# A change to a kernel

A Trainium2 kernel in raw Bass. Each change is traced through the code before it is run; then its result is given, and at the end why.

## The inputs

The reference program's inputs, by name, type and shape:

~~~text
x: float32 [16, 128, 512]
ctx_2048: float32 [16, 128, 512]
L0_xattn_w: float32 [512]
L0_xattn_u: float32 [512]
L0_ffn_gate_w: float32 [8, 512]
L0_ffn_expert_gate_w: float32 [8, 256, 512]
L0_ffn_expert_up_w: float32 [8, 256, 512]
L0_ffn_expert_down_w: float32 [8, 512, 256]
L0_ffn_shared_gate_w: float32 [1024, 512]
L0_ffn_shared_up_w: float32 [1024, 512]
L0_ffn_shared_down_w: float32 [512, 1024]
L0_ffn_shared_expert_gate_w: float32 [1, 512]
~~~

## The kernel

This version passes the check below. Parts that the changes do not touch are left out, as marked.

~~~python
from contextlib import ExitStack
import concourse.bass as bass
from concourse import mybir
F32, F16, I32, U32 = mybir.dt.float32, mybir.dt.float16, mybir.dt.int32, mybir.dt.uint32
ALU, ACT, AX = mybir.AluOpType, mybir.ActivationFunctionType, mybir.AxisListType
ds = bass.ds
P = 128
B, T, H = 16, 128, 512
E, IE, IS, TOPK = 8, 256, 1024, 2
HC = H // P
IC = IE // P
SU = IS // IE
NSLOT = (TOPK * B * T + E * (P - 1)) // P
GUW, DW = HC * 2 * IE, IC * H
UW = GUW + DW
LAG = 2
NX = LAG + 1
NB = 6
SPLIT0 = 1
XS = 1024.0
EPS = 1e-5
RN = E + 1
SHARED, ROUTER = E, E + 1
S_GU, S_D, TANH, KAPPA, YINV = range(5)
HI_LO = [(0, 0), (0, 1), (1, 0)]
WKV0 = E * UW
SH0 = WKV0 + 4 * 2 * H
N_EXP = SU * B
GATHERS = 4
PADS = B * T
LISTS = E * B
XW = H + E
TOP_STEPS, GATE_STEPS, NORM_STEPS, SCALE_STEPS = 5, 1, 4, 10
CONSTS, WKVC = 17, 6
LIST_STEPS, ZEROS, PROBS = 5, 5, 4
def wait_from(eng, sem, value):
    if not (isinstance(value, int) and value <= 0):
        eng.wait_ge(sem, value)
def span(ap, start, n):
    return ap[:, start:start + n] if isinstance(start, int) else ap[:, ds(start, n)]
def rows(dram, t):
    return dram[t * P:(t + 1) * P, :] if isinstance(t, int) else dram[ds(t * P, P), :]
def turns(eng, turn):
    for i in range(SPLIT0):
        turn(i)
    turn(SPLIT0, shared_split=True)
    turn(LAG, j=0, se=0)
    turn(LAG + 1, j=1, se=1, he=0)
    with eng.Fori(LAG + 2, LAG + E - 1) as i:
        turn(i, j=i - LAG, se=i - LAG, he=i - (LAG + 1), le=i - (LAG + 2))
    turn(LAG + E - 1, j=E - 1, he=E - 2, le=E - 3)
    turn(LAG + E, j=E, le=E - 2)
    with eng.Fori(LAG + E + 1, B - 2) as i:
        turn(i, j=i - LAG)
    turn(B - 2, j=B - 2 - LAG)
    turn(B - 1, j=B - 1 - LAG)
class Link:
    def __init__(self, eng, sem):
        self.eng, self.sem, self.n = eng, sem, 0
    def __call__(self, ins):
        self.n += 1
        ins.then_inc(self.sem, 1)
        self.eng.wait_ge(self.sem, self.n)
def build(nc, x, ctx_t, wu, wr, wgu, wd, out):
    ctx = ExitStack()
    with ctx:
        def sb(name, shape, dt=F32):
            return ctx.enter_context(nc.sbuf_tensor(name, shape, dt))
        def bank(name):
            return ctx.enter_context(nc.psum_tensor(name, [P, 512], F32))
        def sems(names):
            return [ctx.enter_context(nc.semaphore(n)) for n in names.split()]
        xn_dram = nc.dram_tensor("xn_rows", (B * T + P, XW), F32).ap()
        ids_dram = nc.dram_tensor("lists", ((LISTS + 1) * P, 1), I32).ap()
        ids_tiles = ids_dram.rearrange("(r p) a -> r (p a)", p=P)
        wall = sb("wall", [P, SH0 + SU * UW])
        wall16 = wall[:, :].bitcast(F16)
        xt = sb("xt", [P, NX * 2 * H], F16)
# ... lines 79 to 100 left out
        posi, toki, listi = sb("posi", [P, TOPK], I32), sb("toki", [P, 1], I32), sb("listi", [P, 1], I32)
        eidi, idsi, wsl = sb("eidi", [P, NSLOT], I32), sb("idsi", [P, NSLOT], I32), sb("wsl", [P, NSLOT])
        idx = [sb(f"idx{i}", [P, 1], I32) for i in range(GATHERS)]
        adx = [sb(f"adx{i}", [P, 1], I32) for i in range(2)]
        iota8, iotaj, iotap = sb("iota8", [P, E]), sb("iotaj", [P, NSLOT]), sb("iotap", [P, 1])
        half_y = sb("half_y", [P, 1])
        def taken(n, at=[0]):
            at[0] += n
            return cb[:, at[0] - n:at[0]]
        r_d, r_sum, r_inv = taken(B * E), taken(B), taken(B)
        r_cnt, r_tiles, r_end, r_off = taken(E).bitcast(I32), taken(E), taken(E), taken(E)
        r_cmp, r_eid, r_row, r_one, r_of = taken(NSLOT * E), taken(NSLOT), taken(E), taken(E), taken(2)
        ids_back, ids_float = yb[0:NSLOT, 0:P].bitcast(I32), yb[0:NSLOT, P:2 * P]
        late = [(B - NB + k) % NB for k in range(NB)]
        xg = [xb[:, k * XW:(k + 1) * XW] for k in late[0:GATHERS]]
        ye = [xb[:, k * XW:k * XW + H] for k in late[GATHERS:]]
        xe = [kb[:, :].bitcast(F16), xnb[:, :].bitcast(F16)]
        KT, YT, XT, LG = bank("KT"), bank("YT"), bank("XT"), bank("LG")
        GU = [bank("GU0"), bank("GU1")]
        HT, DN = bank("HT"), bank("DN")
        small_ld, x_ld, c_ld, e_ld = sems("small_ld x_ld c_ld e_ld")
        sh_ld, sh_lo = sems("sh_ld0 sh_ld1 sh_ld2 sh_ld3"), sems("sh_lo0 sh_lo1 sh_lo2 sh_lo3")
        xn_st, out_st, added = sems("xn_st out_st added")
        consts, tables, tables_act = sems("consts tables tables_act")
        stat1, agg1, norm1, k_rdy, k_t, kp1, exps, v1, v2 = sems(
            "stat1 agg1 norm1 k_rdy k_t kp1 exps v1 v2")
        scans, nd, rcp, ymul, y_rdy, y_t, x1_rdy, stat2, agg2, norm2 = sems(
            "scans nd rcp ymul y_rdy y_t x1_rdy stat2 agg2 norm2")
        xn_rdy, xn_t, x_hi, x_lo, logits, lg_rdy, gate_tanh, top, gated = sems(
            "xn_rdy xn_t x_hi x_lo logits lg_rdy gate_tanh top gated")
        gu, tanh, a1, h_rdy, h_t, h_hi, h_lo, dn, dn_free = sems("gu tanh a1 h_rdy h_t h_hi h_lo dn dn_free")
        sq, sq_sum, sq_red, exponents, scale_step, w_hi, w_ws, w_lo = sems(
            "sq sq_sum sq_red exponents scale_step w_hi w_ws w_lo")
        token, masked, ranked, listed, probs_st, weighed, rt, rt_exp, rt_pos, ids_zero, ids_zst, scattered, ids_ld, ids_f, ids_t, ids_rdy = sems(
            "token masked ranked listed probs_st weighed rt rt_exp rt_pos ids_zero ids_zst scattered ids_ld ids_f ids_t ids_rdy")
        gather = sems("gather0 gather1 gather2 gather3")
        idx_rdy, adx_rdy, g_t, g_hi, g_lo, wr_lo, half_rdy, waited = sems(
            "idx_rdy adx_rdy g_t g_hi g_lo wr_lo half_rdy waited")
        def wkv(t, r, n=1):
            if isinstance(t, int):
                return wall[:, WKV0 + ((t % 2) * 4 + r) * H:WKV0 + ((t % 2) * 4 + r + n) * H]
            return wall[:, ds((t % 2) * (4 * H) + (WKV0 + r * H), n * H)]
        def wkv_chunk(t, r, c):
            off = WKV0 + r * H + c * T
            if isinstance(t, int):
                return wall[:, (t % 2) * 4 * H + off:(t % 2) * 4 * H + off + T]
            return wall[:, ds((t % 2) * (4 * H) + off, T)]
        def part(buf, t):
            return buf[:, (t % 2) * H:(t % 2 + 1) * H] if isinstance(t, int) else buf[:, ds((t % 2) * H, H)]
        def xrow(t):
            return span(xb, (t % NB) * XW, H)
        def xt_row(t, lo):
            return span(xt, (t % NX) * (2 * H) + lo * H, H)
        def split(base, off, n):
            return wall16[:, 2 * base + off:2 * base + off + n] if isinstance(base, int) \
                else wall16[:, ds(base * 2 + off, n)]
        def gate_up(base, lo, c, n=1):
            return split(base, lo * GUW + c * 2 * IE, n * 2 * IE)
        def down(base, lo, c, n=1):
            return split(base, 2 * GUW + lo * DW + c * H, n * H)
        def scale(row, k):
            return span(scl, row * 5 + k, 1)
        def sh_base(s):
            return SH0 + s * UW
        def plain(eng):
            eng.sem_inc(waited, 1)
        block = ctx.enter_context(nc.Block())
        @block.sync
        def _(sp):
            def load_x(t):
                wait_from(sp, out_st, (t - (NB - 1)) * 16)
                plain(sp)
                wait_from(sp, x_ld, t * 16)
                plain(sp)
                sp.dma_start(xrow(t), rows(x, t)).then_inc(x_ld, 16)
            def load_ctx(t):
                wait_from(sp, y_rdy, t - 1)
                plain(sp)
                wait_from(sp, c_ld, t * 16)
                plain(sp)
                sp.dma_start(part(cb, t), rows(ctx_t, t)).then_inc(c_ld, 16)
            def store_xn(t):
                sp.wait_ge(xn_rdy, t + 1)
                plain(sp)
                sp.dma_start(rows(xn_dram, t)[:, 0:H], xnb[:]).then_inc(xn_st, 16)
            def store_sum(j):
                sp.wait_ge(dn_free, j + 1)
                plain(sp)
                wait_from(sp, out_st, j * 16)
                plain(sp)
                sp.dma_start(rows(out, j), xrow(j)).then_inc(out_st, 16)
# ... lines 192 to 205 left out
            load_ctx(0)
            sp.wait_ge(ids_zero, 2)
            sp.dma_start(ids_tiles[0:LISTS, :], xnb[:, 0:P].bitcast(I32)).then_inc(ids_zst, 16)
            sp.dma_start(ids_tiles[LISTS:LISTS + 1, :], xnb[0:1, 0:P].bitcast(I32)).then_inc(ids_zst, 16)
            sp.dma_start(xn_dram[PADS:PADS + P, 0:H], yb[:]).then_inc(ids_zst, 16)
            sp.dma_start(xn_dram[PADS:PADS + P, H:XW], yb[:, 0:E]).then_inc(ids_zst, 16)
            sp.dma_start(out[PADS:PADS + P, :], yb[:]).then_inc(ids_zst, 16)
            for s in range(SU):
                sp.dma_start(span(wall, (4 + s) * UW, GUW), wgu[E + s]).then_inc(sh_ld[s], 16)
# ... lines 215 to 220 left out
            load_expert(1)
            def turn(i, j=None, se=None, he=None, le=None, shared_split=False):
                is_first, is_last = isinstance(i, int) and i == 0, isinstance(i, int) and i == B - 1
                if not is_first and not is_last:
                    load_ctx(i + 1)
                if se is not None and not (isinstance(se, int) and se < 2):
                    load_expert(se)
                if not is_first:
                    store_xn(i - 1)
                if j is not None and not (isinstance(j, int) and j == 0):
                    store_sum(j - 1)
                if not (isinstance(i, int) and (i == 0 or i >= B - 2)):
                    load_x(i + 2)
            turns(sp, turn)
            store_xn(B - 1)
            sp.wait_ge(y_rdy, B)
            load_expert(E - 1)
            store_sum(B - LAG - 1)
            sp.wait_ge(rt, PROBS)
            sp.dma_start(xn_dram[0:PADS, H:XW].rearrange("(t p) e -> p t e", p=P),
                         r_d.rearrange("p (t e) -> p t e", e=E)).then_inc(probs_st, 16)
            for j in range(B - LAG, B - 1):
                store_sum(j)
            store_sum(B - 1)
# ... lines 245 to 247 left out
        def _(pool):
            link = Link(pool, consts)
            pool.memset(yb[:], 0.0).then_inc(ids_zero, 1)
            pool.iota(xnb[:, 0:P].bitcast(I32), [[1, P]], base=PADS, channel_multiplier=0).then_inc(ids_zero, 1)
            for buf in (ssq, ssqe, scf, sci):
                link(pool.memset(buf[:], 0))
# ... lines 254 to 269 left out
            def norm(t, k, stats_rdy, steps, used):
                pool.wait_ge(stats_rdy, t + 1)
                wait_from(pool, used, t)
                plain(pool)
                nc.gpsimd.tensor_scalar(nrm[:, k, 0:1], mv[:, k, 1:2], EPS, None, ALU.add).then_inc(steps, 1)
                nc.gpsimd.tensor_scalar(nrm[:, k, 1:2], mv[:, k, 0:1], -1.0, None, ALU.mult).then_inc(steps, 1)
                pool.wait_ge(steps, t * NORM_STEPS + 2)
                nc.gpsimd.tensor_tensor(nrm[:, k, 2:3], nrm[:, k, 0:1], mhalf[:], ALU.pow).then_inc(steps, 1)
                pool.wait_ge(steps, t * NORM_STEPS + 3)
                nc.gpsimd.tensor_tensor(nrm[:, k, 3:4], nrm[:, k, 1:2], nrm[:, k, 2:3], ALU.mult).then_inc(steps, 1)
            def first_product(t):
                pool.wait_ge(c_ld, t * 16 + 16)
                pool.wait_ge(exps, t + 1)
                nc.gpsimd.tensor_tensor(wkv(t, 1), wkv(t, 0), part(cb, t), ALU.mult).then_inc(v1, 1)
            def second_product(t):
                nc.gpsimd.tensor_tensor(wkv(t, 3), wkv(t, 2), part(cb, t), ALU.mult).then_inc(v2, 1)
            def expert_lo(e, k):
                raw = (e + 1) * UW + k * (GUW // 2)
                hi, lo = (gate_up(e * UW, q, 0, HC) if k < 2 else down(e * UW, q, 0, IC) for q in range(2))
                if k == 0:
                    pool.wait_ge(w_ws, e * 3 + 3)
                if k < 2:
                    half = GUW // 2
                    hi, lo = split(e * UW, k * half, half), split(e * UW, GUW + k * half, half)
                ins = nc.gpsimd.tensor_tensor(lo, span(wall, raw, GUW // 2), hi, ALU.subtract)
                if k == 2:
                    ins.then_inc(w_lo, 1)
            def scales(k, row):
                base = 0 if isinstance(k, int) and k == 0 else k * SCALE_STEPS + 1
                TS, n = nc.gpsimd.tensor_scalar, 0
                def step(ins, wait=True):
                    nonlocal n
                    n += 1
                    ins.then_inc(scale_step, 1)
                    if wait:
                        pool.wait_ge(scale_step, base + n)
                        plain(pool)
                pool.wait_ge(exponents, k * 3 + 3)
                plain(pool)
                field = [scf[:, 4 + f:5 + f] for f in range(5)]
                e_gu, e_d, h_gu, h_d, tmp = (scf[:, c:c + 1] for c in (0, 1, 2, 3, 9))
                step(TS(scf[:, 0:4], sci[:, 0:4], 1.0, None, ALU.mult))
                step(TS(scf[:, 4:6], scf[:, 2:4], -1.0, 205.0, ALU.mult, ALU.add), False)
                step(TS(field[TANH], h_gu, 38.0, None, ALU.add), False)
                step(TS(tmp, h_gu, 2.0, 83.0, ALU.mult, ALU.add), False)
                step(TS(field[YINV], e_gu, -84.0, None, ALU.add))
                step(nc.gpsimd.tensor_tensor(field[KAPPA], tmp, e_gu, ALU.subtract), False)
                step(nc.gpsimd.tensor_tensor(field[YINV], field[YINV], h_d, ALU.add))
                step(TS(field[YINV], field[YINV], 0.0, 254.0, ALU.max, ALU.min))
                step(TS(sci[:, 4:9], scf[:, 4:9], float(1 << 23), None, ALU.mult))
                step(pool.tensor_copy(span(scl, row * 5, 5).bitcast(I32), sci[:, 4:9]))
                assert n == SCALE_STEPS
            norm(0, 0, agg1, norm1, k_rdy)
            def scatter(t):
                if isinstance(t, int) and t == 0:
                    pool.wait_ge(ids_zst, ZEROS * 16)
                else:
                    pool.wait_ge(scattered, t * (TOPK * 16))
                    plain(pool)
                    pool.tensor_scalar(toki[:], toki[:], P, None, ALU.add).then_inc(token, 1)
                    pool.wait_ge(token, t)
                    plain(pool)
                pool.wait_ge(listed, t * LIST_STEPS + LIST_STEPS)
                plain(pool)
                for k in range(TOPK):
                    pool.indirect_dma_start(ids_dram, bass.IndirectOffsetOnAxis(ap=posi[:, k:k + 1], axis=0),
                                            toki[:], None).then_inc(scattered, 16)
            scales(0, ROUTER)
            nc.gpsimd.tensor_scalar(scale(ROUTER, YINV), scale(ROUTER, TANH), 2.0, None,
                                    ALU.mult).then_inc(scale_step, 1)
            def turn(i, j=None, se=None, he=None, le=None, shared_split=False):
                if not (isinstance(i, int) and i == B - 1):
                    norm(i + 1, 0, agg1, norm1, k_rdy)
                first_product(i)
                if not (isinstance(i, int) and i == 0):
                    norm(i - 1, 1, agg2, norm2, xn_rdy)
                second_product(i)
                if le is not None:
                    for k in range(3):
                        expert_lo(le, k)
                if se is not None:
                    scales(se + 2, se)
                if not (isinstance(i, int) and i < 3):
                    scatter(i - 3)
                if shared_split:
                    scales(1, SHARED)
            turns(pool, turn)
            norm(B - 1, 1, agg2, norm2, xn_rdy)
            for t in range(B - 3, B):
                scatter(t)
            scales(E + 1, E - 1)
            pool.wait_ge(scattered, TOPK * B * 16)
            pool.wait_ge(rt_pos, 2)
            pool.indirect_dma_start(ids_back, None, ids_tiles,
                                    bass.IndirectOffsetOnAxis(ap=listi[0:NSLOT, 0:1], axis=0)).then_inc(ids_ld, 16)
            pool.wait_ge(ids_rdy, 1)
            pool.wait_ge(xn_st, 16 * B)
            pool.wait_ge(probs_st, 16)
            pool.wait_ge(out_st, 16 * (B - 2))
            def gather_tile(j, r):
                if not isinstance(j, int):
                    pool.wait_ge(gather[r], (j - r) // GATHERS * 16)
                elif j >= GATHERS:
                    pool.wait_ge(gather[r], j // GATHERS * 16)
                pool.tensor_copy(idx[r][:], span(idsi, j, 1)).then_inc(idx_rdy, 1)
                wait_from(pool, weighed, j - GATHERS + 1)
                plain(pool)
                pool.wait_ge(idx_rdy, j + 1)
                plain(pool)
                pool.indirect_dma_start(xg[r], None, xn_dram, bass.IndirectOffsetOnAxis(ap=idx[r][:, 0:1], axis=0)
                                        ).then_inc(gather[r], 16)
            def add_rows(j, r):
                wait_from(pool, added, j * 16)
                plain(pool)
                pool.tensor_copy(adx[r][:], span(idsi, j, 1)).then_inc(adx_rdy, 1)
                pool.wait_ge(dn_free, j + (B + 1))
                plain(pool)
                pool.wait_ge(adx_rdy, j + 1)
# ... lines 388 to 393 left out
            for j in range(GATHERS + 1, 2 * GATHERS):
                gather_tile(j, j % GATHERS)
                add_rows(j - (GATHERS + 1), (j + 1) % 2)
            with pool.Fori(2, (NSLOT - GATHERS) // GATHERS + 1) as m:
                for r in range(GATHERS):
                    gather_tile(m * GATHERS + r, r)
# ... lines 400 to 406 left out
        def _(act):
            def square(src, junk, n, out1):
                nc.scalar.activation(junk, src, ACT.Square, accum_out=out1).then_inc(sq, 1)
# ... lines 410 to 415 left out
            def first_norm(t):
                act.wait_ge(norm1, (t + 1) * NORM_STEPS)
                wait_from(act, k_t, t)
                plain(act)
                nc.scalar.activation(kb[:], xrow(t), ACT.Identity, bias=nrm[:, 0, 3:4],
                                     scale=nrm[:, 0, 2:3]).then_inc(k_rdy, 1)
            def second_norm(t):
                act.wait_ge(norm2, (t + 1) * NORM_STEPS)
                wait_from(act, xn_t, t)
                wait_from(act, xn_st, 16 * t)
                if isinstance(t, int) and t == 0:
                    act.wait_ge(ids_zst, ZEROS * 16)
                plain(act)
                nc.scalar.activation(xnb[:], xrow(t), ACT.Identity, bias=nrm[:, 1, 3:4],
                                     scale=nrm[:, 1, 2:3]).then_inc(xn_rdy, 1)
            def both_exps(t):
                act.wait_ge(kp1, t + 1)
                wait_from(act, ymul, t - 1)
                plain(act)
                for c in range(HC):
                    nc.scalar.activation(wkv_chunk(t, 2, c), wkv_chunk(t, 1, c), ACT.Exp, bias=wkvc[:, 4, c:c + 1])
                nc.scalar.activation(wkv(t, 0), wkv(t, 1), ACT.Exp).then_inc(exps, 1)
            def act_hi(t):
                act.wait_ge(xn_t, t + 1)
                if not isinstance(t, int) or t >= NX:
                    act.wait_ge(gu, (t - NX + 1) * SU)
                plain(act)
                nc.scalar.activation(xt_row(t, 0), XT[:], ACT.Copy, scale=XS).then_inc(x_hi, 1)
# ... lines 444 to 450 left out
            def unit_tanh(n, par, row):
                act.wait_ge(gu, n + 1)
                wait_from(act, h_rdy, n - 1)
                plain(act)
                nc.scalar.activation(th[par][:], GU[par][:, 0:IE], ACT.Tanh, scale=scale(row, TANH)).then_inc(tanh, 1)
            def unit_hi(n, par):
                act.wait_ge(h_t, n + 1)
                wait_from(act, dn, n - 1)
                nc.scalar.activation(hx[par][:, 0:IE], HT[:, 0:IE], ACT.Copy).then_inc(h_hi, 1)
            def shared_square(s):
                act.wait_ge(sh_ld[s], 32)
                wait_from(act, sq_sum, 1)
                raw = (4 + s) * UW
                square(span(wall, raw, GUW), span(wall, sh_base(s), GUW), GUW, ssq[:, s:s + 1])
                square(span(wall, raw + GUW, DW), span(wall, sh_base(s) + GUW, DW), DW, ssq[:, SU + s:SU + s + 1])
# ... lines 466 to 472 left out
            def expert_square(e, k):
                if k == 0:
                    act.wait_ge(e_ld, (e + 1) * 32)
                    plain(act)
                    act.wait_ge(sq_sum, e + 2)
                act.wait_ge(sq, e * 3 + (2 * SU + 1 + k))
                plain(act)
                n = GUW // 2
                square(span(wall, (e + 1) * UW + k * n, n), junk[:], n, ssqe[:, (0, 2, 1)[k]:(0, 2, 1)[k] + 1])
            def expert_piece(e, k):
                half = GUW // 2
                raw = span(wall, (e + 1) * UW + k % 3 * half, half)
                if k == 0:
                    act.wait_ge(scale_step, e * SCALE_STEPS + (3 * SCALE_STEPS + 1))
                    plain(act)
                    wait_from(act, w_lo, e)
                    plain(act)
                if k < 3:
                    hi = split(e * UW, k * half, half) if k < 2 else down(e * UW, 0, 0, IC)
                    nc.scalar.activation(hi, raw, ACT.Copy, scale=scale(e, S_GU if k < 2 else S_D)).then_inc(w_hi, 1)
                else:
                    act.wait_ge(w_hi, e * 3 + (2 * SU + 2 + k - 3))
                    plain(act)
                    nc.scalar.activation(raw, raw, ACT.Copy, scale=scale(e, S_GU if k < 5 else S_D)).then_inc(w_ws, 1)
            first_norm(0)
            act.wait_ge(scale_step, SCALE_STEPS + 1)
            nc.scalar.activation(wr_hl[:, 0, :], wr_raw[:], ACT.Copy, scale=scale(ROUTER, S_GU)).then_inc(w_hi, 1)
            shared_square(0)
            def turn(i, j=None, se=None, he=None, le=None, shared_split=False):
                is_first, is_last = isinstance(i, int) and i == 0, isinstance(i, int) and i == B - 1
                n = None if j is None else j * SU
                def square_(k):
                    if se is not None:
                        expert_square(se, k)
                def piece(k):
                    if he is not None:
                        expert_piece(he, k)
                both_exps(i)
                if is_first:
                    shared_square(1)
                    shared_square(2)
                if n is not None and not (isinstance(j, int) and j == 0):
                    unit_hi(n - 1, 1)
                square_(0)
                if n is not None:
                    unit_tanh(n, 0, SHARED)
                if not is_first:
                    second_norm(i - 1)
                square_(1)
                if n is not None:
                    unit_hi(n, 0)
                square_(2)
                if n is not None:
                    unit_tanh(n + 1, 1, SHARED)
                if not (isinstance(i, int) and i < 2):
                    router_out(i - 2)
                if not is_first:
                    act_hi(i - 1)
                if not is_last:
                    first_norm(i + 1)
                if n is not None:
                    unit_hi(n + 1, 1)
                    piece(0)
                    unit_tanh(n + 2, 0, SHARED)
                piece(1)
                piece(2)
                if n is not None:
                    unit_hi(n + 2, 0)
                    piece(3)
                    unit_tanh(n + 3, 1, SHARED)
                piece(4)
                piece(5)
                if is_first:
                    shared_square(3)
                if shared_split:
                    for s in range(SU):
                        shared_hi(s)
            turns(act, turn)
            def shared_tile(j, beside=lambda u: None):
                n = SU * j
                unit_hi(n - 1, 1)
                for u in range(SU):
                    unit_tanh(n + u, u % 2, SHARED)
                    beside(u)
                    if u < SU - 1:
                        unit_hi(n + u, u % 2)
            def last_of_mix(u):
                if u == 0:
                    second_norm(B - 1)
                if u == 1:
                    router_out(B - 2)
                    act_hi(B - 1)
                if u == 2:
                    router_out(B - 1)
                if u == 3:
                    expert_square(E - 1, 0)
                    expert_square(E - 1, 1)
            def last_expert(u):
                if u == 1:
                    expert_piece(E - 1, 0)
                if u == 2:
                    expert_piece(E - 1, 1)
                    expert_piece(E - 1, 2)
            shared_tile(B - LAG, last_of_mix)
            act.wait_ge(rt, 1)
            nc.scalar.activation(r_d, r_d, ACT.Exp).then_inc(rt_exp, 1)
            expert_square(E - 1, 2)
            shared_tile(B - LAG + 1, last_expert)
            def gathered_hi(j, r):
                act.wait_ge(g_t, j + 1)
                wait_from(act, gu, N_EXP + j - 1)
                nc.scalar.activation(xe[r][:, 0:H], XT[:], ACT.Copy, scale=XS).then_inc(g_hi, 1)
            def expert_unit(j, r, ahead=True):
                e = act.value_load(span(eidi[0:1, :], j, 1), min_val=0, max_val=E - 1)
                if ahead:
                    gathered_hi(j + 1, 1 - r)
                unit_hi(N_EXP + j - 1, (N_EXP + 1 + r) % 2)
                unit_tanh(N_EXP + j, (N_EXP + r) % 2, e)
            act.wait_ge(rt_pos, 2)
            gathered_hi(0, 0)
            expert_unit(0, 0)
            with act.Fori(0, (NSLOT - 3) // 2) as m:
                expert_unit(m * 2 + 1, 1)
                expert_unit(m * 2 + 2, 0)
            expert_unit(NSLOT - 2, 1)
            expert_unit(NSLOT - 1, 0, ahead=False)
            unit_hi(N_EXP + NSLOT - 1, 0)
        @block.tensor
        def _(pe):
            def transposes(dst, src, n, done):
                for c in range(n):
                    ins = nc.tensor.transpose(dst[:, c * P:(c + 1) * P], src[:, c * P:(c + 1) * P], ident[:])
                ins.then_inc(done, 1)
            def keys_t(t):
                pe.wait_ge(k_rdy, t + 1)
                wait_from(pe, kp1, t)
                transposes(KT, kb, HC, k_t)
            def y_back(t):
                pe.wait_ge(y_rdy, t + 1)
                wait_from(pe, x1_rdy, t)
                transposes(YT, yb, HC, y_t)
            def xn_t_(t):
                pe.wait_ge(xn_rdy, t + 1)
                wait_from(pe, x_lo, t)
                transposes(XT, xnb, HC, xn_t)
# ... lines 618 to 638 left out
            def ranks(t):
                pe.wait_ge(masked, t * 2 + 2)
                pe.wait_ge(lg_rdy, t + 2 if not isinstance(t, int) else min(t + 2, B))
                nc.tensor.matmul(LG[:, 16:16 + E], tri[:], mask[:], start=True, stop=True)
                nc.tensor.matmul(LG[:, 16 + E:16 + 2 * E], ones[:], mask[:], start=True, stop=True).then_inc(ranked, 1)
            def products(par, lhs, base, first, last):
                for m in range(first, last):
# ... lines 646 to 649 left out
            def hidden_t(n, par):
                pe.wait_ge(h_rdy, n + 1)
                wait_from(pe, h_lo, n)
                transposes(HT, hb[par], IC, h_t)
# ... lines 654 to 673 left out
            def shared_down(j, u):
                return sh_base(u), u == 0, u == SU - 1, j
# ... lines 676 to 689 left out
            keys_t(0)
            def turn(i, j=None, se=None, he=None, le=None, shared_split=False):
                is_first, is_last = isinstance(i, int) and i == 0, isinstance(i, int) and i == B - 1
                if j is None:
                    if not is_first:
                        xn_t_(i - 1)
                    keys_t(i + 1)
                    y_back(i)
                    if is_first:
                        sum_squares(1, 2 * SU + 1, 0)
                else:
                    def beside(u):
                        if u == 0:
                            if not (isinstance(i, int) and i < 4):
                                pe.wait_ge(listed, (i - 4) * LIST_STEPS + 2)
                            router(i - 2, E + 1 if se is None else i + (2 - LAG))
                        if u == 1:
                            xn_t_(i - 1)
                        if u == 2 and not (isinstance(i, int) and i < 3):
                            ranks(i - 3)
                        if u == 2 and se is not None:
                            sum_squares(se + 2, se * 3 + (2 * SU + 4), i - 1)
                    shared_units(j, beside)
                    if not is_last:
                        keys_t(i + 1)
                    y_back(i)
            turns(pe, turn)
            def last_of_mix(u):
                if u == 0:
                    pe.wait_ge(listed, (B - 4) * LIST_STEPS + 2)
                    router(B - 2, E + 1)
                if u == 1:
                    xn_t_(B - 1)
                    ranks(B - 3)
                if u == 2:
                    pe.wait_ge(listed, (B - 3) * LIST_STEPS + 2)
                    router(B - 1)
                    ranks(B - 2)
                if u == 3:
                    pe.wait_ge(listed, (B - 2) * LIST_STEPS + 2)
                    ranks(B - 1)
            def last_steps(u):
                if u == 0:
                    pe.wait_ge(listed, (B - 1) * LIST_STEPS + 2)
                    sum_squares(1 + E, 2 * SU + 1 + 3 * E, B)
                if u == 2:
                    pe.wait_ge(ids_f, 1)
                    nc.tensor.transpose(KT[:, 0:NSLOT], ids_float, ident[0:NSLOT, 0:NSLOT]).then_inc(ids_t, 1)
            shared_units(B - LAG, last_of_mix)
            shared_units(B - LAG + 1, last_steps)
            def gathered_t(j, r):
                pe.wait_ge(gather[r], 16 * (j // GATHERS + 1) if isinstance(j, int)
                           else ((j - r) // GATHERS) * 16 + 16)
                wait_from(pe, g_lo, j)
                transposes(XT, xg[r], HC, g_t)
            def expert_of(j):
                return pe.value_load(span(eidi[0:1, :], j, 1), min_val=0, max_val=E - 1) * UW
# ... lines 747 to 755 left out
            pe.wait_ge(w_lo, E)
            pe.wait_ge(rt_pos, 2)
            gathered_t(0, 0)
            for j in range(GATHERS):
                expert_unit(j, j)
            with pe.Fori(1, (NSLOT - GATHERS) // GATHERS + 1) as m:
                for r in range(GATHERS):
                    expert_unit(m * GATHERS + r, r)
# ... lines 764 to 770 left out
        def _(dve):
            TT, STT = nc.vector.tensor_tensor, nc.vector.scalar_tensor_tensor
            def grid(ap):
                return ap.rearrange("p (c t) -> p c t", t=T)
            def keys(t):
                dve.wait_ge(k_t, t + 1)
                wait_from(dve, ymul, t - 1)
                TT(wkv(t, 1), KT[:], growth[:], ALU.subtract).then_inc(kp1, 1)
            def scan_e(t):
                dve.wait_ge(c_ld, t * 16 + 16)
                dve.wait_ge(v1, t + 1)
                nc.vector.tensor_tensor_scan(wkv(t, 0), decay[:], wkv(t, 0), 0.0, ALU.mult, ALU.add).then_inc(scans, 1)
            def scan_ev(t):
                nc.vector.tensor_tensor_scan(wkv(t, 1), decay[:], wkv(t, 1), 0.0, ALU.mult, ALU.add).then_inc(scans, 1)
            def add_now(t):
                dve.wait_ge(scans, t * 2 + 2)
                dve.wait_ge(v2, t + 1)
                now, before = grid(wkv(t, 2, 2))[:, :, 1:T], grid(wkv(t, 0, 2))[:, :, 0:T - 1]
                TT(now, now, before, ALU.add).then_inc(nd, 1)
            def reciprocals(t, first, n):
                if first == 0:
                    dve.wait_ge(nd, t + 1)
                for c in range(first, first + n):
                    a = wkv_chunk(t, 2, c)
                    nc.vector.reciprocal(a, a).then_inc(rcp, 1)
            def quotient(t):
                dve.wait_ge(rcp, t * HC + HC)
                wait_from(dve, y_t, t)
                if isinstance(t, int) and t == 0:
                    dve.wait_ge(ids_zst, ZEROS * 16)
                TT(yb[:], wkv(t, 3), wkv(t, 2), ALU.mult).then_inc(ymul, 1)
                dve.wait_ge(ymul, t + 1)
                nc.vector.tensor_scalar(grid(yb[:])[:, :, 0:1], grid(part(cb, t))[:, :, 0:1], 1.0, None,
                                        ALU.mult).then_inc(y_rdy, 1)
            def read_row(t, k, stat):
                plain(dve)
                nc.vector.bn_stats(st6[:, k, :], xrow(t)).then_inc(stat, 1)
            def mean_var(t, k, stat, agg, used):
                dve.wait_ge(stat, t + 1)
                wait_from(dve, used, t * NORM_STEPS)
                plain(dve)
                nc.vector.bn_aggr(mv[:, k, :], st6[:, k, :]).then_inc(agg, 1)
# ... lines 813 to 825 left out
            def act_lo(t):
                dve.wait_ge(x_hi, t + 1)
                STT(xt_row(t, 1), XT[:], XS, xt_row(t, 0), ALU.mult, ALU.subtract).then_inc(x_lo, 1)
            def small_steps(t=None, l=None, k=None):
                TS, base = nc.vector.tensor_scalar, None if l is None else l * LIST_STEPS
                if t is not None:
                    dve.wait_ge(lg_rdy, t + 1)
                    plain(dve)
                    nc.vector.max(mx8[:], lgt[:, 0:E]).then_inc(top, 1)
                if k is not None:
                    if not isinstance(k, int) or k > 0:
                        dve.wait_ge(scale_step, k * SCALE_STEPS + 1)
                        plain(dve)
                    dve.wait_ge(sq_sum, k + 1)
                    plain(dve)
                    if isinstance(k, int) and k == 1:
                        ins = nc.vector.tensor_reduce(scw[:], LG[:, 0:2 * SU].rearrange("p (a s) -> p a s", s=SU),
                                                      AX.X, ALU.max)
                    else:
                        ins = nc.vector.tensor_copy(scw[:], LG[:, 0:2])
                    ins.then_inc(sq_red, 1)
                if l is not None:
                    dve.wait_ge(ranked, l + 1)
                    TT(pos[:], counts[:], LG[:, 16:16 + E], ALU.add).then_inc(listed, 1)
                if t is not None:
                    dve.wait_ge(top, t * TOP_STEPS + 1)
                    plain(dve)
                    nc.vector.max_index(ix8[:], mx8[:], lgt[:, 0:E]).then_inc(top, 1)
                if k is not None:
                    dve.wait_ge(sq_red, k + 1)
                    TS(sci[:, 0:2], scw[:].bitcast(I32), 23, None, ALU.logical_shift_right).then_inc(exponents, 1)
                if l is not None:
                    dve.wait_ge(listed, base + 1)
                    TT(counts[:], counts[:], LG[:, 16 + E:16 + 2 * E], ALU.add).then_inc(listed, 1)
                    TT(pos2[:], ones2[:], pos[:].unsqueeze(1).to_broadcast([P, TOPK, E]), ALU.mult).then_inc(listed, 1)
                if t is not None:
                    dve.wait_ge(gate_tanh, t + 1)
                    TS(span(gate, t, 1), sg[:], 1.0, half_y[:], ALU.add, ALU.mult).then_inc(gated, 1)
                if k is not None:
                    dve.wait_ge(exponents, k * 3 + 1)
                    TS(sci[:, 2:4], sci[:, 0:2], 1, None, ALU.add).then_inc(exponents, 1)
                if t is not None:
                    TS(span(lga, t * E, E), lgt[:, 0:E], 1.0, None, ALU.mult).then_inc(top, 1)
                    TS(span(mxa, t, 1), mx8[:, 0:1], 1.0, None, ALU.mult).then_inc(top, 1)
                if l is not None:
                    dve.wait_ge(listed, base + 3)
                    nc.vector.tensor_reduce(posf[:], pos2[:], AX.X, ALU.add).then_inc(listed, 1)
                if k is not None:
                    dve.wait_ge(exponents, k * 3 + 2)
                    TS(sci[:, 2:4], sci[:, 2:4], 1, None, ALU.logical_shift_right).then_inc(exponents, 1)
                if t is not None:
                    dve.wait_ge(top, t * TOP_STEPS + 2)
                    wait_from(dve, masked, t * 2)
                    TS(chosen[:], ix8[:, 0:TOPK], 1.0, None, ALU.mult).then_inc(top, 1)
                if l is not None:
                    dve.wait_ge(listed, base + 4)
                    wait_from(dve, scattered, l * (TOPK * 16))
                    TS(posi[:], posf[:], 1.0, None, ALU.mult).then_inc(listed, 1)
            def choices(t):
                dve.wait_ge(top, t * TOP_STEPS + TOP_STEPS)
                wait_from(dve, listed, t * LIST_STEPS)
                TT(ones2[:], iota8[:].unsqueeze(1).to_broadcast([P, TOPK, E]),
                   chosen[:].unsqueeze(2).to_broadcast([P, TOPK, E]), ALU.is_equal).then_inc(masked, 1)
                dve.wait_ge(masked, t * 2 + 1)
                TT(mask[:], ones2[:, 0, :], ones2[:, 1, :], ALU.add).then_inc(masked, 1)
            def shared_lo(s):
                raw, base = (4 + s) * UW, sh_base(s)
# ... lines 893 to 907 left out
            def hidden(n, par, row):
                dve.wait_ge(tanh, n + 1)
                STT(th[par][:], th[par][:], 1.0, GU[par][:, 0:IE], ALU.add, ALU.mult).then_inc(a1, 1)
                dve.wait_ge(a1, n + 1)
                wait_from(dve, h_t, n - 1)
                STT(hb[par][:], th[par][:], scale(row, KAPPA), GU[par][:, IE:2 * IE], ALU.mult,
                    ALU.mult).then_inc(h_rdy, 1)
            def hidden_lo(n, par):
                dve.wait_ge(h_hi, n + 1)
                TT(hx[par][:, IE:2 * IE], HT[:, 0:IE], hx[par][:, 0:IE], ALU.subtract).then_inc(h_lo, 1)
            def accumulate(j):
                dve.wait_ge(gated, j * GATE_STEPS + GATE_STEPS)
                dve.wait_ge(dn, j * SU + SU)
                STT(xrow(j), DN[:], span(gate, j, 1), xrow(j), ALU.mult, ALU.add).then_inc(dn_free, 1)
# ... lines 922 to 928 left out
            link(nc.vector.tensor_scalar(k_[1], k_[0], -1.0, None, ALU.mult))
            link(TT(k_[2], u, k_[1], ALU.max))
            link(TT(k_[3], k_[1], k_[2], ALU.subtract))
            link(TT(k_[4], u, k_[0], ALU.add))
            link(nc.vector.tensor_scalar(k_[5], w, 0.0, None, ALU.min))
            assert link.n == WKVC
            dve.wait_ge(tables_act, 2)
            for c in range(HC):
                link(nc.vector.tensor_scalar(growth[:, c * T:(c + 1) * T], decay[:, c * T:(c + 1) * T],
                                             k_[0][:, c:c + 1], k_[3][:, c:c + 1], ALU.mult, ALU.subtract))
            for c in range(HC):
                link(nc.vector.tensor_scalar(decay[:, c * T:(c + 1) * T], decay[:, c * T:(c + 1) * T],
                                             0.0, k_[6][:, c:c + 1], ALU.is_gt, ALU.mult))
            small_steps(k=0)
            dve.wait_ge(w_hi, 1)
            STT(wr_hl[:, 1, :], wr_raw[:], scale(ROUTER, S_GU), wr_hl[:, 0, :], ALU.mult,
                ALU.subtract).then_inc(wr_lo, 1)
            def turn(i, j=None, se=None, he=None, le=None, shared_split=False):
                is_first, is_last = isinstance(i, int) and i == 0, isinstance(i, int) and i == B - 1
                n = None if j is None else j * SU
                later = n is not None and not (isinstance(j, int) and j == 0)
                keys(i)
                stats_and_residual(None if is_last else i + 1, None if is_first else i - 1)
                if not (isinstance(i, int) and i < 3):
                    choices(i - 3)
                if shared_split:
                    small_steps(k=1)
                if later:
                    hidden_lo(n - 1, 1)
                scan_e(i)
                if n is not None:
                    hidden(n, 0, SHARED)
                scan_ev(i)
                add_now(i)
                if n is not None:
                    hidden_lo(n, 0)
                if later:
                    accumulate(j - 1)
                if n is not None:
                    hidden(n + 1, 1, SHARED)
                reciprocals(i, 0, 2)
                if n is not None:
                    hidden_lo(n + 1, 1)
                reciprocals(i, 2, 1)
                if n is not None:
                    hidden(n + 2, 0, SHARED)
                reciprocals(i, 3, 1)
                quotient(i)
                if n is not None:
                    hidden_lo(n + 2, 0)
                if not is_first:
                    act_lo(i - 1)
                if isinstance(i, int) and i == 2:
                    dve.wait_ge(scale_step, 2 * SCALE_STEPS + 1)
                    nc.vector.tensor_scalar(half_y[:], scale(SHARED, YINV), 0.5, None, ALU.mult).then_inc(half_rdy, 1)
                    dve.wait_ge(half_rdy, 1)
                small_steps(None if isinstance(i, int) and i < 2 else i - 2,
                            None if isinstance(i, int) and i < 3 else i - 3, None if se is None else se + 2)
                if n is not None:
                    hidden(n + 3, 1, SHARED)
                if shared_split:
                    for s in range(SU):
                        shared_lo(s)
            turns(dve, turn)
            def shared_tile(j, beside=lambda u: None):
                n = SU * j
                hidden_lo(n - 1, 1)
                for u in range(SU):
                    hidden(n + u, u % 2, SHARED)
                    if u == 1:
                        accumulate(j - 1)
                    beside(u)
                    if u < SU - 1:
                        hidden_lo(n + u, u % 2)
            def last_of_mix(u):
                if u == 0:
# ... lines 1005 to 1014 left out
                if u == 3:
                    probabilities()
                    small_steps(l=B - 1)
            step = Link(dve, rt)
            def probabilities():
                r3 = r_d.rearrange("p (t e) -> p t e", e=E)
                dve.wait_ge(top, TOP_STEPS * B)
                step(TT(r3, lga[:, :].rearrange("p (t e) -> p t e", e=E),
                        mxa[:].unsqueeze(2).to_broadcast([P, B, E]), ALU.subtract))
                dve.wait_ge(rt_exp, 1)
                step(nc.vector.tensor_reduce(r_sum, r3, AX.X, ALU.add))
                step(nc.vector.reciprocal(r_inv, r_sum))
                step(TT(r3, r3, r_inv.unsqueeze(2).to_broadcast([P, B, E]), ALU.mult))
                assert step.n == PROBS
            def tiles_of_lists():
                TS = nc.vector.tensor_scalar
                dve.wait_ge(listed, LIST_STEPS * B)
                step(TT(r_one, counts[:], starts[:], ALU.subtract))
                step(TS(r_cnt, r_one, float(P - 1), None, ALU.add))
# ... lines 1034 to 1047 left out
                step(nc.vector.tensor_reduce(r_eid, r_cmp.rearrange("p (j e) -> p j e", e=E), AX.X, ALU.add))
                TS(eidi[:], r_eid, float(E - 1), None, ALU.min).then_inc(rt_pos, 2)
            shared_tile(B - LAG, last_of_mix)
            def route_ends(u):
                if u == 0:
                    small_steps(k=E + 1)
                    tiles_of_lists()
                if u == 1:
                    dve.wait_ge(ids_ld, 16)
                    nc.vector.tensor_copy(ids_float, ids_back).then_inc(ids_f, 1)
                if u == 2:
                    dve.wait_ge(ids_t, 1)
                    nc.vector.tensor_copy(idsi[:], KT[:, 0:NSLOT]).then_inc(ids_rdy, 1)
                if u == 3:
                    last_expert_lo(0)
            shared_tile(B - LAG + 1, route_ends)
            last_expert_lo(1)
            def gathered_lo(j, r):
                dve.wait_ge(g_hi, j + 1)
                STT(xe[r][:, H:2 * H], XT[:], XS, xe[r][:, 0:H], ALU.mult, ALU.subtract).then_inc(g_lo, 1)
            def expert_rows(j, r):
                e = dve.value_load(span(eidi[0:1, :], j, 1), min_val=0, max_val=E - 1)
                if isinstance(j, int) and j < 2:
                    dve.wait_ge(out_st, 16 * B)
                else:
                    dve.wait_ge(added, j * 16 - 16)
                dve.wait_ge(weighed, j + 1)
                dve.wait_ge(dn, j + (N_EXP + 1))
                nc.vector.tensor_scalar(ye[r], DN[:], scale(e, YINV), span(wsl, j, 1), ALU.mult,
                                        ALU.mult).then_inc(dn_free, 1)
            def expert_unit(j, q, ahead=True):
                r = q % 2
                e = dve.value_load(span(eidi[0:1, :], j, 1), min_val=0, max_val=E - 1)
                if ahead:
                    gathered_lo(j + 1, 1 - r)
                hidden_lo(N_EXP + j - 1, 1 - r)
                nc.vector.tensor_scalar(span(wsl, j, 1), span(xg[q], e + H, 1), 1.0, None, ALU.mult).then_inc(weighed, 1)
                if isinstance(j, int) and j == 1:
                    accumulate(B - 1)
                if not (isinstance(j, int) and j < 2):
                    expert_rows(j - 2, r)
                hidden(N_EXP + j, r, e)
            dve.wait_ge(rt_pos, 2)
            gathered_lo(0, 0)
            for j in range(GATHERS):
                expert_unit(j, j)
            with dve.Fori(1, (NSLOT - GATHERS) // GATHERS + 1) as m:
                for q in range(GATHERS):
                    expert_unit(m * GATHERS + q, q)
            for j in range(NSLOT // GATHERS * GATHERS, NSLOT):
                expert_unit(j, j % GATHERS, ahead=j < NSLOT - 1)
            expert_rows(NSLOT - 2, NSLOT % 2)
            hidden_lo(N_EXP + NSLOT - 1, 0)
            expert_rows(NSLOT - 1, (NSLOT - 1) % 2)
def kernel(**inputs):
    import numpy as np
    from concourse import bacc
    from concourse.bass_utils import run_bass_kernel_spmd
    def halves(gate, up):
        both = np.stack([gate.reshape(-1, IE, HC, P), up.reshape(-1, IE, HC, P)], axis=1)
        return both.transpose(0, 4, 3, 1, 2).reshape(-1, P, GUW)
    def downs(w):
        return w.reshape(-1, H, IC, P).transpose(0, 3, 2, 1).reshape(-1, P, DW)
    a = {n: np.asarray(v) for n, v in inputs.items()}
    ffn = {n[len("L0_ffn_"):]: v for n, v in a.items() if n.startswith("L0_ffn_")}
    wr = np.concatenate([ffn["gate_w"], ffn["shared_expert_gate_w"]], axis=0)
# ... lines 1114 to 1125 left out
    aps = {n: nc.dram_tensor(n, v.shape, F32, kind="ExternalInput").ap() for n, v in arrays.items()}
    out = nc.dram_tensor("out", (B * T + P, H), F32, kind="ExternalOutput").ap()
# ... lines 1128 to 1131 left out
~~~

## The check

Each version is built for the chip and then run in the instruction-level simulator with its race detector on. The run must end, and the outputs must be finite and agree with the reference within bounds. A version can fail by a data race, a semaphore race, a deadlock, NaN or inf, wrong values, a read of memory that it has not written, or a refusal by the build. The simulator fills memory that was never written with NaN and refuses most reads of bytes that still belong to an earlier tile.

## Change 1, to the kernel above

~~~diff
--- before.py
+++ after.py
@@ -46,7 +46,8 @@
     turn(SPLIT0, shared_split=True)
     turn(LAG, j=0, se=0)
     turn(LAG + 1, j=1, se=1, he=0)
-    with eng.Fori(LAG + 2, LAG + E - 1) as i:
+    turn(LAG + 2, j=2, se=2, he=1, le=0)
+    with eng.Fori(LAG + 3, LAG + E - 1) as i:
         turn(i, j=i - LAG, se=i - LAG, he=i - (LAG + 1), le=i - (LAG + 2))
     turn(LAG + E - 1, j=E - 1, he=E - 2, le=E - 3)
     turn(LAG + E, j=E, le=E - 2)
@@ -131,8 +132,9 @@
         gu, tanh, a1, h_rdy, h_t, h_hi, h_lo, dn, dn_free = sems("gu tanh a1 h_rdy h_t h_hi h_lo dn dn_free")
         sq, sq_sum, sq_red, exponents, scale_step, w_hi, w_ws, w_lo = sems(
             "sq sq_sum sq_red exponents scale_step w_hi w_ws w_lo")
-        token, masked, ranked, listed, probs_st, weighed, rt, rt_exp, rt_pos, ids_zero, ids_zst, scattered, ids_ld, ids_f, ids_t, ids_rdy = sems(
-            "token masked ranked listed probs_st weighed rt rt_exp rt_pos ids_zero ids_zst scattered ids_ld ids_f ids_t ids_rdy")
+        token, masked, ranked, listed, scattered, probs_st, weighed, rt, rt_exp, rt_pos = sems(
+            "token masked ranked listed scattered probs_st weighed rt rt_exp rt_pos")
+        ids_zero, ids_zst, ids_ld, ids_f, ids_t, ids_rdy = sems("ids_zero ids_zst ids_ld ids_f ids_t ids_rdy")
         gather = sems("gather0 gather1 gather2 gather3")
         idx_rdy, adx_rdy, g_t, g_hi, g_lo, wr_lo, half_rdy, waited = sems(
             "idx_rdy adx_rdy g_t g_hi g_lo wr_lo half_rdy waited")
@@ -340,22 +342,22 @@
             def turn(i, j=None, se=None, he=None, le=None, shared_split=False):
                 if not (isinstance(i, int) and i == B - 1):
                     norm(i + 1, 0, agg1, norm1, k_rdy)
-                first_product(i)
                 if not (isinstance(i, int) and i == 0):
                     norm(i - 1, 1, agg2, norm2, xn_rdy)
+                first_product(i)
                 second_product(i)
+                if not (isinstance(i, int) and i < 4):
+                    scatter(i - 4)
                 if le is not None:
                     for k in range(3):
                         expert_lo(le, k)
                 if se is not None:
                     scales(se + 2, se)
-                if not (isinstance(i, int) and i < 3):
-                    scatter(i - 3)
                 if shared_split:
                     scales(1, SHARED)
             turns(pool, turn)
             norm(B - 1, 1, agg2, norm2, xn_rdy)
-            for t in range(B - 3, B):
+            for t in range(B - 4, B):
                 scatter(t)
             scales(E + 1, E - 1)
             pool.wait_ge(scattered, TOPK * B * 16)
@@ -504,20 +506,26 @@
                 def square_(k):
                     if se is not None:
                         expert_square(se, k)
-                def piece(k):
+                def hi_part(k):
                     if he is not None:
                         expert_piece(he, k)
+                def scaled(k):
+                    if le is not None:
+                        expert_piece(le, k)
                 both_exps(i)
+                if n is not None and not (isinstance(j, int) and j == 0):
+                    unit_hi(n - 1, 1)
                 if is_first:
                     shared_square(1)
                     shared_square(2)
-                if n is not None and not (isinstance(j, int) and j == 0):
-                    unit_hi(n - 1, 1)
-                square_(0)
+                scaled(3)
                 if n is not None:
                     unit_tanh(n, 0, SHARED)
+                square_(0)
                 if not is_first:
                     second_norm(i - 1)
+                scaled(4)
+                scaled(5)
                 square_(1)
                 if n is not None:
                     unit_hi(n, 0)
@@ -532,16 +540,12 @@
                     first_norm(i + 1)
                 if n is not None:
                     unit_hi(n + 1, 1)
-                    piece(0)
                     unit_tanh(n + 2, 0, SHARED)
-                piece(1)
-                piece(2)
-                if n is not None:
                     unit_hi(n + 2, 0)
-                    piece(3)
                     unit_tanh(n + 3, 1, SHARED)
-                piece(4)
-                piece(5)
+                hi_part(0)
+                hi_part(1)
+                hi_part(2)
                 if is_first:
                     shared_square(3)
                 if shared_split:
@@ -955,22 +959,21 @@
                     small_steps(k=1)
                 if later:
                     hidden_lo(n - 1, 1)
-                scan_e(i)
                 if n is not None:
                     hidden(n, 0, SHARED)
+                scan_e(i)
                 scan_ev(i)
-                add_now(i)
-                if n is not None:
-                    hidden_lo(n, 0)
                 if later:
                     accumulate(j - 1)
                 if n is not None:
+                    hidden_lo(n, 0)
+                add_now(i)
+                if n is not None:
                     hidden(n + 1, 1, SHARED)
                 reciprocals(i, 0, 2)
+                reciprocals(i, 2, 1)
                 if n is not None:
                     hidden_lo(n + 1, 1)
-                reciprocals(i, 2, 1)
-                if n is not None:
                     hidden(n + 2, 0, SHARED)
                 reciprocals(i, 3, 1)
                 quotient(i)
@@ -1081,7 +1084,8 @@
                 if ahead:
                     gathered_lo(j + 1, 1 - r)
                 hidden_lo(N_EXP + j - 1, 1 - r)
-                nc.vector.tensor_scalar(span(wsl, j, 1), span(xg[q], e + H, 1), 1.0, None, ALU.mult).then_inc(weighed, 1)
+                nc.vector.tensor_scalar(span(wsl, j, 1), span(xg[q], e + H, 1), 1.0, None,
+                                            ALU.mult).then_inc(weighed, 1)
                 if isinstance(j, int) and j == 1:
                     accumulate(B - 1)
                 if not (isinstance(j, int) and j < 2):
~~~

### Trace

1. The diff, in order.
 - `turns`: turn 4 is peeled (`j=2, se=2, he=1, le=0`) and the Fori runs from 5 to 8.
 - Semaphore names: `scattered` moves between two lists; the same 16 names remain.
 - Pool `turn`: `norm(i-1,1)` moves ahead of `first_product`; `scatter(i-3)` becomes `scatter(i-4)`, ahead of `expert_lo`; the tail scatters 12 to 15. Touches toki, posi, ids_dram, `scattered`, `token`.
 - ACT `turn`: pieces 3 to 5 now run for `le`, early in the turn; pieces 0 to 2 run for `he`, at the end; `square_(0)` follows `unit_tanh(n)`; `unit_hi(n-1,1)` precedes the first-turn squares. Touches wall, w_hi, w_ws, w_lo, sq.
 - DVE `turn`: `hidden(n)` goes before `scan_e`; `accumulate` before `hidden_lo(n)` and `add_now`; `reciprocals(i,2,1)` before `hidden_lo(n+1)`.
 - `expert_unit` on DVE: a line break only.

2. Peel. With LAG=2 and E=8 the turns are 0, 1, 2, 3, 4, Fori 5..8, 9, 10, Fori 11..13, 14, 15. Each occurs once. For turn 4 the loop formula gives j=2, se=2, he=1, le=0, matching the literal. All five engines use `turns`. In the Fori, scatter's t is 1..4, so the branch for `t == 0`, which waits `ids_zst`, is needed only in turn 4, where t is the integer 0. That explains the peel. Integer and register forms of `wkv`, `part`, `span` and `rows` give the same addresses. The body of `load_expert` is left out; it already takes an integer for 1 and 7.

3. Semaphore names. The old list has token, masked, ranked, listed, probs_st, weighed, rt, rt_exp, rt_pos, ids_zero, ids_zst, scattered, ids_ld, ids_f, ids_t, ids_rdy. The new lists have 10 and 6 names, the same set, unpacked in matching order.

4. Pool norm order. Does `norm(i-1,1)` need something that waits for `first_product(i)`? It waits `agg2 >= i` and `xn_rdy >= i-1`. DVE calls `stats_and_residual(i+1, i-1)` right after `keys(i)`, ahead of `scan_e(i)`, which is the wait on `v1`. Its body is partly unseen, but no other printed call in the turn makes the aggregates, and old Pool already waited agg1 from that same call ahead of `first_product`. `xn_rdy` comes from ACT's `second_norm(i-2)` in turn i-1. No cycle. `second_product` still follows `first_product`'s waits on c_ld and exps.

5. Scatter one turn later. DVE's `small_steps(l=i-3)` in turn i waits `scattered >= (i-3)*32`, so scatters 0..i-4 must be complete. Pool issues `scatter(i-4)` in turn i after both products. Its `listed >= (i-4)*5+5` comes from DVE turn i-1. Example i=5: Pool waits listed >= 10, produced by l=1 in turn 4; DVE l=2 then waits scattered >= 64, met by scatters 0 and 1. Nothing before this scatter on Pool needs DVE's small_steps of turn i. The scatter stands ahead of `scales`, which waits on exponents from that same small_steps. No cycle.

6. Does the later scatter open a race on posi or toki? DVE rewrites posi only after `scattered >= l*32`, and scatter(l) is not issued until `listed >= l*5+5`, so no later increment can fill that count. toki changes after `scattered >= t*32` and is read after `token >= t`. This observes the Trainium skill's DMA page: a DMA's data has landed only at its full 16, and another in-flight DMA may fill a shared count early. Here each wait counts every DMA issued up to then.

7. Tail of scatter. Turn 15 issues scatter(11), then `norm(15,1)`, then 12..15. DVE l=13 needs scattered >= 416, so scatter(12), now behind `norm(15,1)`, which waits `agg2 >= 16`. DVE's lines in `last_of_mix` are partly left out. PE settles it: `xn_t_(B-1)` waits `xn_rdy >= 16` and precedes `ranks(13)` (there printed `ranks(B-3)`=13), and xn_rdy 16 comes from second_norm(15), which waits norm2 of `norm(15,1)`. DVE l=13 waits `ranked >= 14` before its scattered wait, so agg2 is already past. `scatter(12)` needs listed 65, from l=12 in DVE turn 15. Closed. The total is 16*32=512, equal to `TOPK * B * 16`.

8. ACT pieces. Expert e gets pieces 0..2 in turn e+3 and 3..5 in turn e+4. he runs 0..6 over turns 3..9, and le 0..6 over turns 4..10, so no expert is missed; expert 7 keeps its separate tail. w_hi before expert 0 is 1+8=9. Piece 3 of e waits e*3+10, pieces 4 and 5 wait e*3+11 and +12, all incremented in the previous turn. The in-place write of raw therefore follows the hi reads.

9. Pool `expert_lo(i-4)` waits `w_ws >= (i-4)*3+3`. Those increments now arise in ACT turn i, from `scaled(3..5)`. What does ACT wait for ahead of them? kp1, ymul, h_t and dn in `unit_hi(n-1,1)`, gu and h_rdy in `unit_tanh(n)`, `e_ld`, `sq_sum` and `sq` in `square_(0)`, norm2, xn_t and xn_st of i-1, and its own w_hi. Pool issues that norm2 before `expert_lo`. sq_sum >= se+2 comes from the previous turn's sum. No wait on Pool's expert_lo of this turn occurs there.

10. `hi_part(0)` in turn i, e=i-3, waits `w_lo >= i-3`, which is Pool's expert_lo(i-4), released by step 9. It also waits `scale_step >= e*10+31`; at i=4, e=1 that is 41, reached by scales(3) in Pool turn 3. hi(e) overwrites [e*UW, (e+1)*UW), which is raw(e-1), whose last reader is expert_lo(e-1), covered by w_lo. At turn 10, scaled(6) feeds expert_lo(6), giving w_lo 7 for expert 7's piece. Closed.

11. The other ACT moves. `square_(2)` still precedes `unit_tanh(n+1)`, so PE's `sum_squares` at u=2 sees no later producer. unit_hi and unit_tanh keep their mutual order. `unit_hi(n-1,1)` and the first-turn squares never occur together.

12. DVE: `hidden(n)` before `scan_e(i)`. It waits tanh n+1; ACT gets there through both_exps(i), which needs keys(i), already issued. No PE unit input needs the scan of turn i; `y_back(i)` closes the PE turn. Closed.

13. DVE: `accumulate(j-1)` before `hidden_lo(n)` is the sharp one. It waits `dn >= 4j`, the down product of unit n-1. Could PE put that after something needing h_lo(n)? `shared_units` is left out, so bound it from the old order: there accumulate preceded hidden(n+1), so down(n-1) cannot follow anything needing h_rdy n+2, which rules out hidden_t(n+1). The other consumer of h_lo n+1 is down(n), which comes after down(n-1). hidden_t(n) needs only h_rdy n+1 and h_lo n, both already given. `gated >= j` is from turn i-1. No printed PE wait involves nd, scans or add_now.

14. The remaining DVE moves: `add_now` still follows both scans and v2, reciprocals follow nd, and quotient waits all four rcp. wkv is read and written in the same dependency order. GU and HT guards (h_rdy, h_lo, tanh) are semaphore-carried and keep their sequence per unit, so no bank pair becomes unordered.

15. Weighing. No counter disagrees, no cycle was found, and no operand form is new except register `le` in ACT pieces, the form `he` already had. The riskiest change is the early `accumulate`, closed by the dn argument of step 13; next is hi's overwrite of the former raw, closed by `wait_from(act, w_lo, e)`. What remains is the unseen bodies. The forecast is a pass.

Verdict before the run: it passes the check (chance of passing: 88 in 100).

### Result

The version passed the check.

## Why change 1 passed

A near version failed with a data race:

~~~text
RaceCondition: Single-core race (core 0)
READ(toki) without proper synchronization with prior op WRITE(toki) which is Pool instruction #116, but this READ is only synchronized with Pool instructions through #113. The current op is SDMA packets on SWDGE queue 0 (qPoolDynamic) engines 0,1,2,3,4,5,6,7,8,9,10,11,12,13,14,15 (#0 on engine 0).
Prior Instruction I-739 :  PL TensorScalarPtr out=[dt.int32@toki_set:[[1, 128], [1, 1]]] in=[dt.int32@toki_set:[[1, 128], [1, 1]], 128] op0=AluOpType.add reverse0=False op1=AluOpType.bypass reverse1=False apply_transpose=False is_tensor_scalar_addr=False is_scalar_tensor_tensor=False is_tensor_tensor_scan=False negate_second_output=False  update:S[token]++1
[cut]
~~~

From that version to this one (the hunks that bear on the fault; 6 others are left out):

~~~diff
--- before.py
+++ after.py
@@ -47,5 +47,6 @@
     turn(LAG, j=0, se=0)
     turn(LAG + 1, j=1, se=1, he=0)
-    with eng.Fori(LAG + 2, LAG + E - 1) as i:
+    turn(LAG + 2, j=2, se=2, he=1, le=0)
+    with eng.Fori(LAG + 3, LAG + E - 1) as i:
         turn(i, j=i - LAG, se=i - LAG, he=i - (LAG + 1), le=i - (LAG + 2))
     turn(LAG + E - 1, j=E - 1, he=E - 2, le=E - 3)
~~~

The place that could most easily break is `scatter(t)` now that it runs as `scatter(i - 4)`. It chooses its path with `if isinstance(t, int) and t == 0:`. Only that path skips the add to `toki` and waits `ids_zst`.

The near version already had the later scatter, but kept `with eng.Fori(LAG + 2, LAG + E - 1) as i:`. Its loop began at 4, so the first t was a register holding 0. The test failed and the else path ran. `scattered` was waited for at 0, `toki` was raised by 128, and `pool.wait_ge(token, t)` waited for 0, which orders nothing. From then on `token` stood one above t, so each such wait covered one add too few.

The message names this pair: the add with `update:S[token]++1` is Pool #116, and the SWDGE read of `toki` was synchronized only through #113. It does not print the iteration; t = 0 is likely.

The line that prevents it is `turn(LAG + 2, j=2, se=2, he=1, le=0)`. Turn 4 passes the integer 0, and the loop starts at i = 5 with t = 1. There the first add gives token 1 and the wait asks for 1.

The deciding rule, that a DMA's read must be synchronized with the write it depends on, comes from the message. The offset by one comes from the code. The near version would also have stored tokens shifted by 128 and skipped the `ids_zst` wait in scatter (not run).

On a chip. No chip run of this version is shown, and a pass in the simulator leaves that open.

The trace in hindsight. Step 2 decided it: "scatter's t is 1..4", with the integer 0 left to turn 4. Step 6 adds that `toki` "is read after `token >= t`", which holds because the add count equals t. Step 2 tied the peel to the `ids_zst` wait and did not name the spoiled token count, the fault the near run met.

Step 1 is false at "`scattered` moves between two lists": the old code had one list of 16 names, split into 10 and 6, and `scattered` moves within it.

Steps 4, 8, 9 and 13 rested partly on left-out bodies: `stats_and_residual`, `shared_hi`, `sum_squares` and `shared_units`. The pass settles their doubts for the simulator.

To carry over. When a pipeline lag inside a register loop changes, recompute the first index each helper receives. If index 0 has an `isinstance(t, int)` path, check that it still arrives as an integer and that waits such as `wait_ge(token, t)` match the number of increments.
